# A change to a kernel

A Trainium2 kernel in Tile. Each change is traced through the code before it is run; then its result is given, and at the end why.

## The inputs

The reference program's inputs, by name, type and shape:

~~~text
L0_attn_inputs: float32 [8, 1024, 128]
L0_attn_ln_gamma: float32 [128]
L0_attn_ln_beta: float32 [128]
L0_attn_Wq: float32 [16, 16]
L0_attn_bq: float32 [16]
L0_attn_Wk: float32 [16, 16]
L0_attn_bk: float32 [16]
L0_attn_Wv: float32 [16, 16]
L0_attn_bv: float32 [16]
L0_attn_Wp: float32 [16, 16]
L0_attn_u_bias: float32 [8, 16]
L0_attn_v_bias: float32 [8, 16]
L0_attn_Wo: float32 [128, 128]
L0_attn_bo: float32 [128]
L0_ffn_Wr1: float32 [128, 64]
L0_ffn_br1: float32 [64]
L0_ffn_ln_scale: float32 [64]
L0_ffn_ln_bias: float32 [64]
L0_ffn_Wr2: float32 [64, 8]
L0_ffn_br2: float32 [8]
L0_ffn_W1: float32 [8, 128, 1024]
L0_ffn_b1: float32 [8, 1024]
L0_ffn_W2: float32 [8, 512, 128]
L0_ffn_b2: float32 [8, 128]
~~~

## The kernel

This version passes the check below. Parts that the changes do not touch are left out, as marked.

~~~python
import math
# ... lines 2 to 13 stand in the diff
PSUM = bass.MemoryType.PSUM
P = 128
NB, S, D = 8, 1024, 128
H, DH = 8, 16
HG = 4
NG = H // HG
NT = S // P
NTT = NB * NT
QB = 512
NQ = S // QB
TQ = QB // P
# ... lines 25 to 30 stand in the diff
C_SEL4, C_SELD, C_BM, C_ONE = 1280, 1284, 1288, 1296
C_END = 1297
def _constants():
    div = np.exp(np.arange(0, D, 2, dtype=np.float32) * np.float32(-math.log(10000.0) / D))
    w = div.astype(np.float64)
    cst = np.zeros((P, C_END))
    tab_c = np.ones((P, NG, S + 1))
    tab_s = np.zeros((P, NG, S + 1))
    tab_p = np.zeros((P, NG, S))
    pos = np.arange(S + 1, dtype=np.float64)
    for j in range(HG):
        r = 32 * j
        cst[r:r + DH, C_SEL4 + j] = 1.0
        cst[r + DH, C_SELD + j] = 1.0
        cst[r + DH:r + 32, C_ONE] = 1.0
    for h in range(H):
        g, j = divmod(h, HG)
        cst[DH * h:DH * h + DH, C_BM + h] = 1.0
        for d in range(DH):
            cst[DH * h + d, C_PPAD + 128 * g + 32 * j + d] = 1.0
        for f in range(DH // 2):
            wf = w[DH // 2 * h + f]
            a, b = DH * h + 2 * f, DH * h + 2 * f + 1
            ra, rb = 32 * j + DH + 2 * f, 32 * j + DH + 2 * f + 1
            for kind, delta in ((0, S - 1), (2, -1)):
                base = C_RPAD + 512 * g + 128 * kind
                c, s = math.cos(delta * wf), math.sin(delta * wf)
                cst[a, base + ra], cst[b, base + ra] = c, -s
                cst[a, base + rb], cst[b, base + rb] = s, c
                base += 128
                cst[a, base + rb], cst[b, base + rb] = c, -s
                cst[a, base + ra], cst[b, base + ra] = s, c
            tab_c[ra, g] = tab_c[rb, g] = np.cos(pos * wf)
            tab_s[ra, g] = np.sin(pos * wf)
            tab_s[rb, g] = -np.sin(pos * wf)
            tab_p[ra, g] = np.sin(pos[:S] * wf)
# ... lines 67 to 80 stand in the diff
    while live:
        for item in list(live):
            for _ in range(item[1]):
                try:
                    next(item[0])
                except StopIteration:
                    live.remove(item)
                    break
@with_exitstack
def kernel_body(ctx: ExitStack, tc: tile.TileContext, a: dict, out: bass.AP):
    nc = tc.nc
# ... lines 92 to 97 stand in the diff
    ident = keep.tile([P, P], F32, name="ident")
# ... lines 99 to 112 stand in the diff
    r1 = keep.tile([P, NTT], F32, name="r1")
    def rsqrt(pool, r, var, eps, tag):
        v = pool.tile([P, NTT], F32, name=f"rv_{tag}", tag="rs_v")
        nc.vector.tensor_scalar(v, var, float(eps), None, ALU.add)
        s = pool.tile([P, NTT], F32, name=f"rs_{tag}", tag="rs_s")
        nc.scalar.activation(s, v, AF.Sqrt)
        nc.vector.reciprocal(r, s)
        nc.vector.tensor_tensor(s, r, r, ALU.mult)
        nc.vector.tensor_tensor(s, s, v, ALU.mult)
        nc.vector.tensor_scalar(s, s, -0.5, 1.5, ALU.mult, ALU.add)
        nc.vector.tensor_tensor(r, r, s, ALU.mult)
    def moments(pool, mv, src, n):
        st = pool.tile([P, 6], F32, name=f"st_{n}", tag="bnst")
        nc.vector.bn_stats(st, src)
        nc.vector.bn_aggr(mv[:, n, :], st)
    def col(mv, k):
        return mv[:, :, k:k + 1].rearrange("p n o -> p (n o)")
    with ExitStack() as at:
        acst = at.enter_context(tc.tile_pool(name="acst", bufs=1))
        ps_sc = at.enter_context(tc.tile_pool(name="ps_sc", bufs=2, space=PSUM))
        ps_ms = at.enter_context(tc.tile_pool(name="ps_ms", bufs=3, space=PSUM))
        ps_av = at.enter_context(tc.tile_pool(name="ps_av", bufs=1, space=PSUM))
        def wide(name):
            return ps_sc.tile([P, 2, QB], F32, name=name, tag="sc")
        def bank(name):
            return ps_ms.tile([P, QB], F32, name=name, tag="ms")
        cst = acst.tile([P, C_END], F32, name="cst")
        nc.scalar.dma_start(cst, a["cst"])
        tabc = acst.tile([P, NG, S + 1], F32, name="tabc")
        tabs = acst.tile([P, NG, S + 1], F32, name="tabs")
        tabp = acst.tile([P, NG, S], F32, name="tabp")
        gb = acst.tile([P, 2], F32, name="gb")
        sel4 = cst[:, C_SEL4:C_SEL4 + HG]
        seld = cst[:, C_SELD:C_SELD + HG]
        onecol = cst[:, C_ONE:C_ONE + 1]
        identb = acst.tile([P, P], BF16, name="identb")
        make_identity(nc, identb)
        def mask(name, width, base, chan, step):
            m = acst.tile([P, width], BF16, name=name)
            nc.gpsimd.memset(m, 0.0)
            nc.gpsimd.affine_select(out=m, in_=m, compare_op=ALU.is_ge, fill=BIG, base=base,
                                    pattern=[[step, width]], channel_multiplier=chan)
            return m
        mu = mask("mu", P + 1, -2, -1, 1)
        ml = mask("ml", P, 0, 1, -1)
        wq_p = [acst.tile([P, HG, 32], F32, name=f"wq_p{g}") for g in range(NG)]
        wk_p = [acst.tile([P, HG, 32], F32, name=f"wk_p{g}") for g in range(NG)]
        wv_p = [acst.tile([P, HG, 32], F32, name=f"wv_p{g}") for g in range(NG)]
        wo_p = [acst.tile([P, D], F32, name=f"wo_p{g}") for g in range(NG)]
        wc = [acst.tile([P, 4, P], F32, name=f"wc{g}") for g in range(NG)]
        bias = [acst.tile([P, 6], F32, name=f"bias{g}") for g in range(NG)]
        bv_bc = acst.tile([P, HG, 32], F32, name="bv_bc")
        with tc.tile_pool(name="setup", bufs=1) as sp:
            small = sp.tile([DH, 4, DH], F32, name="small")
            for i, n in enumerate(("Wq", "Wk", "Wv", "Wp")):
                nc.scalar.dma_start(small[:, i, :], a[n])
            sb = sp.tile([DH, 3], F32, name="sb")
            for i, n in enumerate(("bq", "bk", "bv")):
                nc.scalar.dma_start(sb[:, i:i + 1], a[n].rearrange("(p o) -> p o", o=1))
            rep = sp.tile([DH, P], F32, name="rep")
            nc.scalar.dma_start(rep, a["rep"])
            uv = sp.tile([P, 2], F32, name="uv")
            for i, n in enumerate(("u_bias", "v_bias")):
                nc.scalar.dma_start(uv[:, i:i + 1], a[n].rearrange("h (d o) -> (h d) o", o=1))
            for i, n in enumerate(("ln_gamma", "ln_beta")):
                nc.scalar.dma_start(gb[:, i:i + 1], a[n].rearrange("(p o) -> p o", o=1))
            row = sp.tile([1, DH + DR + NE], F32, name="row")
            nc.scalar.dma_start(row[:, 0:DH], a["bv"].rearrange("(o p) -> o p", o=1))
            nc.scalar.dma_start(row[:, DH:DH + DR], a["br1"].rearrange("(o p) -> o p", o=1))
            nc.scalar.dma_start(row[:, DH + DR:], a["br2"].rearrange("(o p) -> o p", o=1))
            for g in range(NG):
                nc.vector.memset(wo_p[g], 0.0)
                for j in range(HG):
                    h = HG * g + j
                    nc.scalar.dma_start(wo_p[g][32 * j:32 * j + DH, :], a["Wo"][DH * h:DH * h + DH, :])
# ... lines 188 to 205 stand in the diff
            rp = sp.tile([P, 67], F32, name="rp")
            nc.vector.tensor_copy(rp, pr[:, 0:67])
            pb = bank("pb")
            nc.tensor.matmul(pb[:, 0:DH + DR + NE], lhsT=ones[0:1, :], rhs=row, start=True, stop=True)
            nc.vector.tensor_copy(rows_bc, pb[:, 0:DH + DR + NE])
            nc.vector.memset(bv_bc, 1.0)
            nc.vector.tensor_copy(bv_bc[:, :, 0:DH], rows_bc[:, 0:DH].unsqueeze(1).to_broadcast([P, HG, DH]))
            def blocks(dst, i, h0, n):
                nc.vector.tensor_tensor(
                    dst,
                    rp[:, DH * i:DH * i + DH].unsqueeze(1).to_broadcast([P, n, DH]),
                    cst[:, C_BM + h0:C_BM + h0 + n].unsqueeze(2).to_broadcast([P, n, DH]),
                    ALU.mult,
                )
            for g in range(NG):
                for i, t in ((0, wq_p[g]), (1, wk_p[g]), (2, wv_p[g])):
                    nc.vector.memset(t, 0.0)
                    blocks(t[:, :, 0:DH], i, HG * g, HG)
            wq_b = sp.tile([P, H, DH], F32, name="wq_b")
            blocks(wq_b, 0, 0, H)
            wp_b = sp.tile([P, H, DH], F32, name="wp_b")
            blocks(wp_b, 3, 0, H)
            pt = bank("pt")
            nc.tensor.transpose(pt[:, 0:P], wq_b.rearrange("p h d -> p (h d)"), ident)
            wqT = sp.tile([P, P], F32, name="wqT")
            nc.vector.tensor_copy(wqT, pt[:, 0:P])
            bcol = sp.tile([P, 2], F32, name="bcol")
            nc.vector.tensor_tensor(bcol, uv, rp[:, 64:65].to_broadcast([P, 2]), ALU.add)
            for g in range(NG):
                ppad = cst[:, C_PPAD + P * g:C_PPAD + P * g + P]
                pg = bank(f"pg{g}")
                nc.tensor.matmul(pg, lhsT=wp_b.rearrange("p h d -> p (h d)"),
                                 rhs=cst[:, C_RPAD + 512 * g:C_RPAD + 512 * g + 512], start=True, stop=True)
                gm = sp.tile([P, 4, P], F32, name=f"gm{g}")
                nc.vector.tensor_copy(gm.rearrange("p k c -> p (k c)"), pg)
                pm = bank(f"pm{g}")
                nc.tensor.matmul(pm, lhsT=wqT, rhs=gm.rearrange("p k c -> p (k c)"), start=True, stop=True)
                nc.vector.tensor_copy(wc[g].rearrange("p k c -> p (k c)"), pm)
                nc.vector.tensor_tensor(wc[g][:, 0, :], wc[g][:, 0, :], wq_p[g].rearrange("p j c -> p (j c)"), ALU.add)
                pc = bank(f"pc{g}")
                for k in range(4):
                    nc.tensor.matmul(pc[:, k:k + 1], lhsT=gm[:, k, :], rhs=bcol[:, 1:2], start=True, stop=(k % 2 == 1))
                    if k % 2 == 0:
                        nc.tensor.matmul(pc[:, k:k + 1], lhsT=ppad, rhs=bcol[:, 0:1], start=False, stop=True)
# ... lines 250 to 260 stand in the diff
            r1b = sp.tile([P, NTT], F32, name="r1b")
            rsqrt(sp, r1, col(mv1, 1), 1e-5, "a")
            nc.vector.tensor_tensor(var2, r1, r1, ALU.mult)
# ... lines 264 to 269 stand in the diff
        def normed(pool, b, mean, r, name):
            sl = slice(b * NT, (b + 1) * NT)
            t = pool.tile([P, NT, D], F32, name=name, tag="xn")
            nc.gpsimd.tensor_tensor(t, xall[:, sl, :], mean[:, sl].unsqueeze(2).to_broadcast([P, NT, D]), ALU.subtract)
            nc.gpsimd.tensor_tensor(t, t, r[:, sl].unsqueeze(2).to_broadcast([P, NT, D]), ALU.mult)
            return t
        def prepare(b):
            xn = normed(ap1, b, col(mv1, 0), r1, f"xn{b}")
            pt = wide(f"xt{b}")
            flat = pt.rearrange("p c q -> p (c q)")
            for n in range(NT):
                nc.tensor.transpose(flat[:, n * P:(n + 1) * P], xn[:, n, :], ident)
            xt = ap2.tile([P, S + 1], F32, name=f"xT{b}", tag="xT")
            nc.scalar.activation(xt[:, 0:S], flat, AF.Identity, bias=gb[:, 1:2], scale=gb[:, 0:1])
            nc.gpsimd.memset(xt[:, S:S + 1], 0.0)
            return xt
        def flat(t):
            return t.rearrange("p j c -> p (j c)")
        def spread(src, name):
            nb = ap1.tile([P, QB], F32, name=f"nb_{name}", tag="nb")
            nc.vector.tensor_copy(nb.rearrange("p (n x) -> p n x", x=32), src.unsqueeze(2).to_broadcast([P, TQ * HG, 32]))
            ps = bank(name)
            for n in range(TQ):
                nc.tensor.transpose(ps[:, n * P:(n + 1) * P], nb[:, n * P:(n + 1) * P], ident)
            return ps
        def project(b, g, xt, s):
            u = f"{b}_{g}"
            ql = ap2.tile([P, S], F32, name=f"ql{u}", tag="ql")
            qu = ap2.tile([P, S], F32, name=f"qu{u}", tag="qu")
            ka = ap2.tile([P, S], F32, name=f"ka{u}", tag="ka")
            vt = ap2.tile([P, S + 1], F32, name=f"vt{u}", tag="vt")
            va = ap2.tile([P, NT, P], F32, name=f"va{u}", tag="va")
            bd = ap2.tile([P, NT, HG], F32, name=f"bd{u}", tag="bd")
            s.update(ql=ql, qu=qu, ka=ka, vt=vt, va=va, bd=bd)
            bs = bias[g]
            for hf in range(NQ):
                c0 = hf * QB
                for up, dst in ((0, ql), (1, qu)):
                    k, o = 2 * up, c0 + up
                    pq = wide(f"pq{u}_{hf}_{up}")
                    if up:
                        nc.tensor.matmul(pq[:, 0, :], lhsT=flat(wq_p[g]), rhs=xt[:, c0:c0 + QB], start=True, stop=False)
                    nc.tensor.matmul(pq[:, 0, :], lhsT=wc[g][:, k, :], rhs=xt[:, o:o + QB], start=not up, stop=True)
                    nc.tensor.matmul(pq[:, 1, :], lhsT=wc[g][:, k + 1, :], rhs=xt[:, o:o + QB], start=True, stop=True)
                    t1 = ap1.tile([P, QB], F32, name=f"t1{u}_{hf}_{up}", tag="t1")
                    t2 = ap1.tile([P, QB], F32, name=f"t2{u}_{hf}_{up}", tag="t2")
                    nc.vector.scalar_tensor_tensor(t1, pq[:, 0, :], bs[:, k:k + 1], tabc[:, g, o:o + QB], ALU.add, ALU.mult)
                    nc.vector.scalar_tensor_tensor(t2, pq[:, 1, :], bs[:, k + 1:k + 2], tabs[:, g, o:o + QB], ALU.add, ALU.mult)
                    nc.gpsimd.tensor_tensor(dst[:, c0:c0 + QB], t1, t2, ALU.add)
                    yield
                pk = wide(f"pk{u}_{hf}")
                nc.tensor.matmul(pk[:, 0, :], lhsT=flat(wk_p[g]), rhs=xt[:, c0:c0 + QB], start=True, stop=True)
                nc.tensor.matmul(pk[:, 1, :], lhsT=flat(wv_p[g]), rhs=xt[:, c0:c0 + QB], start=True, stop=True)
                nc.vector.scalar_tensor_tensor(ka[:, c0:c0 + QB], pk[:, 0, :], bs[:, 4:5], tabp[:, g, c0:c0 + QB], ALU.add, ALU.add)
                nc.scalar.activation(vt[:, c0:c0 + QB], pk[:, 1, :], AF.Identity, bias=bs[:, 5:6])
                yield
            nc.gpsimd.memset(vt[:, S:S + 1], 0.0)
            pd = ap1.tile([P, S], F32, name=f"pd{u}", tag="pd")
            nc.gpsimd.tensor_tensor(pd[:, 0:S - 1], ql[:, 0:S - 1], ka[:, 1:S], ALU.mult)
            nc.gpsimd.memset(pd[:, S - 1:S], BIG)
            pv = wide(f"pv{u}").rearrange("p c (n x) -> p (c n) x", x=P)
            for n in range(NT):
                nc.tensor.matmul(pv[:, n, :], lhsT=xt[:, n * P:(n + 1) * P], rhs=flat(wv_p[g]), start=True, stop=True)
            nc.vector.tensor_tensor(va, pv, flat(bv_bc).unsqueeze(1).to_broadcast([P, NT, P]), ALU.add)
            yield
            pb_ = bank(f"pb{u}")
            for n in range(NT):
                nc.tensor.matmul(pb_[:, n * HG:(n + 1) * HG], lhsT=pd[:, n * P:(n + 1) * P], rhs=sel4, start=True, stop=True)
            nc.vector.tensor_copy(flat(bd), pb_[:, 0:NT * HG])
            yield
        def attend(b, g, s):
            u = f"{b}_{g}"
            ql, qu, ka, vt, va, bd = (s[k] for k in ("ql", "qu", "ka", "vt", "va", "bd"))
            neg = ap2.tile([P, NT, HG], F32, name=f"neg{u}", tag="neg")
            avs = {}
            def score(qt, j):
                r, qc = slice(32 * j, 32 * j + 32), slice(qt * P, qt * P + P)
                dg = bank(f"dg{u}_{qt}_{j}")[:, 0:P]
                t = wide(f"sc{u}_{qt}_{j}")
                above = []
                for c in range(NQ):
# ... lines 351 to 359 left out
                    if hi > lo:
                        above.append((c, lo, hi, k0 + lo - qt * P))
# ... lines 362 to 366 left out
                mx = ap3.tile([P, 3], F32, name=f"mx{u}_{qt}_{j}", tag="mx")
                nc.vector.tensor_reduce(mx[:, 0:1], dg, AX.X, ALU.max)
                nc.vector.tensor_reduce(mx[:, 1:2], tf, AX.X, ALU.max)
                nc.vector.tensor_copy(mx[:, 2:3], bd[:, qt, j:j + 1])
                nm = neg[:, qt, j:j + 1]
                nc.vector.tensor_reduce(nm, mx, AX.X, ALU.max, negate=True)
                et = ap3.tile([P, S], F32, name=f"et{u}_{qt}_{j}", tag="et")
                ed = ap3.tile([P, P], F32, name=f"ed{u}_{qt}_{j}", tag="ed")
                nc.scalar.activation(ed, dg, AF.Exp, bias=nm)
                nc.scalar.activation(et, tf, AF.Exp, bias=nm)
                nc.gpsimd.tensor_tensor(et[:, qc], et[:, qc], ed, ALU.add)
                return qt, j, et
            def turn(qt, j, et):
                eT = ap3.tile([P, NT, P], F32, name=f"eT{u}_{qt}_{j}", tag="eT")
                for c in range(NQ):
                    ps = bank(f"tp{u}_{qt}_{j}_{c}")
                    for n in range(TQ):
                        k = c * QB + n * P
                        nc.tensor.transpose(ps[:, n * P:(n + 1) * P], et[:, k:k + P], ident)
                    dst = eT[:, c * TQ:(c + 1) * TQ, :].rearrange("p n q -> p (n q)")
                    if c == 0:
                        nc.scalar.copy(dst, ps)
                    else:
                        nc.vector.tensor_copy(dst, ps)
                return qt, j, eT
            def weigh(qt, j, eT):
                q, n = divmod(qt, TQ)
                if (n, j) == (0, 0):
                    avs[q] = ps_av.tile([P, QB], F32, name=f"av{u}_{q}", tag="av")
                o = avs[q][32 * j:32 * j + 32, n * P:(n + 1) * P]
                for kt in range(NT):
                    nc.tensor.matmul(o, lhsT=va[:, kt, 32 * j:32 * j + 32], rhs=eT[:, kt, :],
                                     start=(kt == 0), stop=(kt == NT - 1))
                return q if (n, j) == (TQ - 1, HG - 1) else None
            def close(q):
                q0, t0 = q * QB, q * TQ
                eb = ap2.tile([P, TQ * HG], F32, name=f"eb{u}_{q}", tag="eb")
                nc.vector.tensor_tensor(eb, flat(bd[:, t0:t0 + TQ, :]), flat(neg[:, t0:t0 + TQ, :]), ALU.add)
                nc.scalar.activation(eb, eb, AF.Exp)
                ctxt = ap2.tile([P, QB], F32, name=f"cx{u}_{q}", tag="cx")
                nc.vector.tensor_tensor(ctxt, spread(eb, f"sb{u}_{q}"), vt[:, q0 + 1:q0 + 1 + QB], ALU.mult)
                nc.vector.tensor_tensor(ctxt, avs[q], ctxt, ALU.add)
                yield
                pn = bank(f"pn{u}_{q}")
                for n in range(TQ):
                    nc.tensor.matmul(pn[:, n * HG:(n + 1) * HG], lhsT=ctxt[:, n * P:(n + 1) * P], rhs=seld, start=True, stop=True)
                rd = ap2.tile([P, TQ * HG], F32, name=f"rd{u}_{q}", tag="rd")
                nc.vector.reciprocal(rd, pn[:, 0:TQ * HG])
                yield
                nc.vector.tensor_tensor(ctxt, ctxt, spread(rd, f"sr{u}_{q}"), ALU.mult)
                yield
                po = bank(f"po{u}_{q}").rearrange("p (n e) -> p n e", e=D)
                for n in range(TQ):
                    nc.tensor.matmul(po[:, n, :], lhsT=ctxt[:, n * P:(n + 1) * P], rhs=wo_p[g], start=True, stop=True)
                t0 = b * NT + q * TQ
                nc.vector.tensor_tensor(xall[:, t0:t0 + TQ, :], po, xall[:, t0:t0 + TQ, :], ALU.add)
                if g == NG - 1:
                    for n in range(t0, t0 + TQ):
                        moments(ap3, mv2, xall[:, n, :], n)
                yield
            scored, turned, closing = [], [], []
            steps = [(qt, j) for qt in range(NT) for j in range(HG)]
            for i in range(len(steps) + 3):
                if i < len(steps):
                    scored.append(score(*steps[i]))
                if i >= 3:
                    q = weigh(*turned.pop(0))
                    if q is not None:
                        closing.append(close(q))
                if 2 <= i < len(steps) + 2:
                    turned.append(turn(*scored.pop(0)))
                if closing and next(closing[0], 0) == 0:
                    closing.pop(0)
                yield
            for c in closing:
                for _ in c:
                    yield
        units = [(b, g) for b in range(NB) for g in range(NG)]
        xts = {0: prepare(0)}
        state = {n: {} for n in units}
        _interleave((project(0, 0, xts[0], state[0, 0]), 1))
        for i, (b, g) in enumerate(units):
            work = [(attend(b, g, state[b, g]), 4)]
            if i + 1 < len(units):
                nb_, ng = units[i + 1]
                if nb_ not in xts:
                    xts[nb_] = prepare(nb_)
# ... lines 454 to 485 stand in the diff
        rh = rk.tile([P, NTT], F32, name="rh")
        rsqrt(rk, rh, col(mvh, 1), 1e-6, "d")
        lg = rk.tile([P, NTT, NE], F32, name="lg")
        for b in range(NB):
            sl = slice(b * NT, (b + 1) * NT)
            hb = hs[:, sl, :]
            nc.gpsimd.tensor_tensor(hb, hb, col(mvh, 0)[:, sl].unsqueeze(2).to_broadcast([P, NT, DR]), ALU.subtract)
            nc.gpsimd.tensor_tensor(hb, hb, rh[:, sl].unsqueeze(2).to_broadcast([P, NT, DR]), ALU.mult)
            pt = ps_w.tile([P, S], F32, name=f"ht{b}", tag="w")
            for n in range(NT):
                nc.tensor.transpose(pt[0:DR, n * P:(n + 1) * P], hs[:, b * NT + n, :], ident)
            hT = r2p.tile([DR, S], F32, name=f"hT{b}", tag="hT")
            nc.scalar.activation(hT, pt[0:DR, :], AF.Gelu_apprx_tanh, bias=lns[:, 1:2], scale=lns[:, 0:1])
            pl = ps_n.tile([P, NT, NE], F32, name=f"pl{b}", tag="n")
            for n in range(NT):
                nc.tensor.matmul(pl[:, n, :], lhsT=hT[:, n * P:(n + 1) * P], rhs=wr2_sb, start=True, stop=True)
            nc.vector.tensor_tensor(lg[:, sl, :], pl, rows_bc[:, DH + DR:].unsqueeze(1).to_broadcast([P, NT, NE]), ALU.add)
        def over(t):
            return t.unsqueeze(2).to_broadcast([P, NTT, NE])
# ... lines 505 to 515 stand in the diff
        def first(sel, src, m):
            nc.vector.tensor_reduce(m, src, AX.X, ALU.max)
            nc.vector.tensor_tensor(tt, src, over(m), ALU.is_equal)
# ... lines 519 to 585 stand in the diff
    import concourse.bacc as bacc
# ... lines 587 to 592 stand in the diff
        arrays[f"in_{n}"] = v
        aps[n] = nc.dram_tensor(f"in_{n}", v.shape, mybir.dt.from_np(v.dtype), kind="ExternalInput").ap()
    out = nc.dram_tensor("out_0", (NB, S, D), F32, kind="ExternalOutput").ap()
    with tile.TileContext(nc) as tc:
        kernel_body(tc, aps, out)
    r = run_bass_kernel_spmd(nc, [arrays], core_ids=[0])
    return r.results[0]["out_0"]
~~~

## The check

Each version is built for the chip and then run in the instruction-level simulator with its race detector on. The run must end, and the outputs must be finite and agree with the reference within bounds. A version can fail by a data race, a semaphore race, a deadlock, NaN or inf, wrong values, a read of memory that it has not written, or a refusal by the build. The simulator fills memory that was never written with NaN and refuses most reads of bytes that still belong to an earlier tile. Tile gives a tile its slot at its first write; tiles of one tag take their slots in the order in which the code first writes them, while other ready work may be reordered; a deadlock over slots is found when the kernel is built.

## Change 1, to the kernel above

~~~diff
--- before.py
+++ after.py
@@ -2,12 +2,14 @@
 from contextlib import ExitStack
 import numpy as np
 import concourse.bass as bass
+import concourse.bass_types as bass_types
 import concourse.tile as tile
 from concourse import mybir
 from concourse.masks import make_identity
 from concourse._compat import with_exitstack
 F32 = mybir.dt.float32
 BF16 = mybir.dt.bfloat16
+I32 = mybir.dt.int32
 AF = mybir.ActivationFunctionType
 ALU = mybir.AluOpType
 AX = mybir.AxisListType
@@ -25,6 +27,13 @@
 NE, FF = 8, 512
 NFC = FF // P
 DR = 64
+BT = 256
+HB = BT // P
+NPAIR = 2 * NB * S
+NBLK = NPAIR // BT + NE - 1
+REG = NB * S
+XW = D + 2
+WW = 2 * FF + NFC * D + 2 * NFC + 1
 SCALE = 1.0 / math.sqrt(D)
 BIG = -1.0e30
 C_PPAD, C_RPAD = 0, 256
@@ -67,14 +76,11 @@
             tab_p[rb, g] = np.cos(pos[:S] * wf)
     tab_c *= SCALE
     tab_s *= SCALE
-    sel8 = np.zeros((NE, NE, P))
-    for e in range(NE):
-        sel8[e, e] = 1.0
     rep = np.zeros((DH, P))
     for h in range(H):
         rep[np.arange(DH), DH * h + np.arange(DH)] = 1.0
     rev = np.tile(NE - np.arange(NE), (P, 1))
-    out = {"cst": cst, "tab_c": tab_c, "tab_s": tab_s, "tab_p": tab_p, "sel8": sel8, "rep": rep, "rev": rev}
+    out = {"cst": cst, "tab_c": tab_c, "tab_s": tab_s, "tab_p": tab_p, "lt": np.triu(np.ones((P, P)), 1), "rep": rep, "rev": rev}
     return {k: np.ascontiguousarray(v, dtype=np.float32) for k, v in out.items()}
 def _interleave(*gens):
     live = list(gens)
@@ -92,6 +98,9 @@
     x_v = a["inputs"].rearrange("b (n p) e -> p (b n) e", p=P)
     out_v = out.rearrange("b (n p) e -> p (b n) e", p=P)
     keep = ctx.enter_context(tc.tile_pool(name="keep", bufs=1))
+    dram = ctx.enter_context(tc.tile_pool(name="dram", bufs=1, space=bass.MemoryType.DRAM))
+    xs = dram.tile([NE * REG + P, XW], F32, name="xs")
+    ys = dram.tile([NPAIR + NBLK * BT, D], F32, name="ys")
     xall = keep.tile([P, NTT, D], F32, name="xall")
     for b in range(NB):
         nc.sync.dma_start(xall[:, b * NT:(b + 1) * NT, :], x_v[:, b * NT:(b + 1) * NT, :])
@@ -99,14 +108,11 @@
     make_identity(nc, ident)
     ones = keep.tile([P, P], F32, name="ones")
     nc.gpsimd.memset(ones, 1.0)
-    w1_sb = keep.tile([P, NE, 2 * FF], F32, name="w1_sb")
     wr1_sb = keep.tile([P, DR], F32, name="wr1_sb")
     wr2_sb = keep.tile([DR, NE], F32, name="wr2_sb")
     lns = keep.tile([DR, 2], F32, name="lns")
-    sel8 = keep.tile([NE, NE, P], F32, name="sel8")
+    lt = keep.tile([P, P], F32, name="lt")
     rev = keep.tile([P, NE], F32, name="rev")
-    b1T = keep.tile([P, NE, 2 * NFC], F32, name="b1T")
-    b2T = keep.tile([P, NE], F32, name="b2T")
     rows_bc = keep.tile([P, DH + DR + NE], F32, name="rows_bc")
     mv1 = keep.tile([P, NTT, 2], F32, name="mv1")
     mv2 = keep.tile([P, NTT, 2], F32, name="mv2")
@@ -188,18 +194,12 @@
             nc.scalar.dma_start(wo_p[0][DH:DH + 1, :], a["bo"].rearrange("(o p) -> o p", o=1))
             for t, n in ((tabc, "tab_c"), (tabs, "tab_s"), (tabp, "tab_p")):
                 nc.scalar.dma_start(t, a[n])
-            b1r = sp.tile([NE * 2 * NFC, P], F32, name="b1r")
-            nc.gpsimd.dma_start(b1r, a["b1"].rearrange("e (c f) -> (e c) f", f=P))
-            b2r = sp.tile([NE, P], F32, name="b2r")
-            nc.gpsimd.dma_start(b2r, a["b2"])
             nc.gpsimd.dma_start(wr1_sb, a["Wr1"])
             nc.gpsimd.dma_start(wr2_sb, a["Wr2"])
             for i, n in enumerate(("ln_scale", "ln_bias")):
                 nc.gpsimd.dma_start(lns[:, i:i + 1], a[n].rearrange("(p o) -> p o", o=1))
-            nc.gpsimd.dma_start(sel8, a["sel8"])
+            nc.gpsimd.dma_start(lt, a["lt"])
             nc.gpsimd.dma_start(rev, a["rev"])
-            for e in range(NE):
-                nc.gpsimd.dma_start(w1_sb[:, e, :], a["W1"][e])
             pr = bank("pr")
             nc.tensor.matmul(pr[:, 0:64], lhsT=rep, rhs=small.rearrange("p w d -> p (w d)"), start=True, stop=True)
             nc.tensor.matmul(pr[:, 64:67], lhsT=rep, rhs=sb, start=True, stop=True)
@@ -250,11 +250,6 @@
                 nc.tensor.matmul(pc[:, 4:6], lhsT=ppad, rhs=rp[:, 65:67], start=True, stop=True)
                 nc.vector.tensor_copy(bias[g], pc[:, 0:6])
                 nc.vector.tensor_tensor(bias[g][:, 5:6], bias[g][:, 5:6], onecol, ALU.add)
-            pt1 = bank("pt1")
-            nc.tensor.transpose(pt1[:, 0:64], b1r, ident[0:64, 0:64])
-            nc.tensor.transpose(pt1[:, 64:64 + NE], b2r, ident[0:NE, 0:NE])
-            nc.vector.tensor_copy(b1T.rearrange("p e c -> p (e c)"), pt1[:, 0:64])
-            nc.vector.tensor_copy(b2T, pt1[:, 64:64 + NE])
             for n in range(NTT):
                 moments(sp, mv1, xall[:, n, :], n)
             var2 = sp.tile([P, NTT], F32, name="var2")
@@ -264,6 +259,11 @@
             nc.vector.tensor_tensor(var2, var2, col(mv1, 1), ALU.mult)
             rsqrt(sp, r1b, var2, 1e-5, "b")
             nc.vector.tensor_tensor(r1, r1, r1b, ALU.mult)
+        zero = acst.tile([P, 8 * XW], F32, name="zero")
+        nc.vector.memset(zero, 0.0)
+        nc.sync.dma_start(ys[NPAIR:NPAIR + P, :], zero[:, 0:D])
+        for r0 in range(0, NE * REG, 8 * P):
+            nc.sync.dma_start(xs[r0:r0 + 8 * P, :].rearrange("(p r) x -> p (r x)", p=P), zero)
         ap1 = at.enter_context(tc.tile_pool(name="ap1", bufs=1))
         ap2 = at.enter_context(tc.tile_pool(name="ap2", bufs=2))
         ap3 = at.enter_context(tc.tile_pool(name="ap3", bufs=3))
@@ -454,32 +454,47 @@
                 work.append((project(nb_, ng, xts[nb_], state[nb_, ng]), 1))
             _interleave(*work)
     fp = ctx.enter_context(tc.tile_pool(name="fp", bufs=1))
-    w2_sb = fp.tile([P, NE, NFC, D], F32, name="w2_sb")
-    for e in range(NE):
-        nc.sync.dma_start(w2_sb[:, e, :, :], a["W2"][e].rearrange("(c f) d -> f c d", f=P))
-    xlT = fp.tile([P, NTT * P], F32, name="xlT")
-    maskT = fp.tile([NE, NTT * P], F32, name="maskT")
+    xs_v = bass_types.dram_disjoint_views(xs, 2 * NTT)
+    ys_v = bass_types.dram_disjoint_views(ys, NBLK * HB)
+    widx = fp.tile([P, NBLK], I32, name="widx")
+    xidx = fp.tile([P, NBLK, HB], I32, name="xidx")
+    yoff = fp.tile([P, NBLK, HB], I32, name="yoff")
     with ExitStack() as ro:
         rk = ro.enter_context(tc.tile_pool(name="rk", bufs=1))
         r2p = ro.enter_context(tc.tile_pool(name="r2p", bufs=2))
         ps_w = ro.enter_context(tc.tile_pool(name="ps_w", bufs=2, space=PSUM))
         ps_n = ro.enter_context(tc.tile_pool(name="ps_n", bufs=2, space=PSUM))
+        rows = rk.tile([P, NTT, 2, XW], F32, name="rows")
+        dsts = rk.tile([P, NTT, 2], I32, name="dsts")
+        nc.gpsimd.iota(dsts, pattern=[[P, NTT], [NB * S, 2]], base=0, channel_multiplier=1)
+        nc.vector.tensor_copy(rows[:, :, :, D + 1:XW].bitcast(I32), dsts.unsqueeze(3))
+        spare = rk.tile([P, XW], F32, name="spare")
+        nc.gpsimd.memset(spare, 0.0)
+        nc.sync.dma_start(xs[NE * REG:NE * REG + P, :], spare)
+        ltb = rk.tile([P, P], BF16, name="ltb")
+        nc.vector.tensor_copy(ltb, lt)
+        onesb = rk.tile([P, P], BF16, name="onesb")
+        nc.gpsimd.memset(onesb, 1.0)
+        offs = rk.tile([P, NE], F32, name="offs")
+        nc.gpsimd.iota(offs, pattern=[[REG, NE]], base=0, channel_multiplier=0, allow_small_or_imprecise_dtypes=True)
         r2 = rk.tile([P, NTT], F32, name="r2")
         rsqrt(rk, r2, col(mv2, 1), 1e-5, "c")
         hs = rk.tile([P, NTT, DR], F32, name="hs")
         mvh = rk.tile([P, NTT, 2], F32, name="mvh")
         for b in range(NB):
             sl = slice(b * NT, (b + 1) * NT)
-            xn = r2p.tile([P, NT, D], F32, name=f"yn{b}", tag="yn")
+            xn = rows[:, sl, 0, 0:D]
             nc.gpsimd.tensor_tensor(xn, xall[:, sl, :], col(mv2, 0)[:, sl].unsqueeze(2).to_broadcast([P, NT, D]), ALU.subtract)
             nc.gpsimd.tensor_tensor(xn, xn, r2[:, sl].unsqueeze(2).to_broadcast([P, NT, D]), ALU.mult)
+            nc.vector.tensor_copy(rows[:, sl, 1, 0:D], xn)
             pt = ps_w.tile([P, S], F32, name=f"yt{b}", tag="w")
             for n in range(NT):
-                nc.tensor.transpose(pt[:, n * P:(n + 1) * P], xn[:, n, :], ident)
-            nc.scalar.copy(xlT[:, b * S:(b + 1) * S], pt)
+                nc.tensor.transpose(pt[:, n * P:(n + 1) * P], rows[:, b * NT + n, 0, 0:D], ident)
+            xlT = r2p.tile([P, S], F32, name=f"xlT{b}", tag="xlT")
+            nc.scalar.copy(xlT, pt)
             ph = ps_n.tile([P, NT, DR], F32, name=f"ph{b}", tag="n")
             for n in range(NT):
-                nc.tensor.matmul(ph[:, n, :], lhsT=xlT[:, b * S + n * P:b * S + (n + 1) * P], rhs=wr1_sb, start=True, stop=True)
+                nc.tensor.matmul(ph[:, n, :], lhsT=xlT[:, n * P:(n + 1) * P], rhs=wr1_sb, start=True, stop=True)
             nc.vector.tensor_tensor(hs[:, sl, :], ph, rows_bc[:, DH:DH + DR].unsqueeze(1).to_broadcast([P, NT, DR]), ALU.add)
             for n in range(b * NT, (b + 1) * NT):
                 moments(r2p, mvh, hs[:, n, :], n)
@@ -505,11 +520,9 @@
         revb = rev.unsqueeze(1).to_broadcast([P, NTT, NE])
         ex = rk.tile([P, NTT, NE], F32, name="ex")
         tt = rk.tile([P, NTT, NE], F32, name="tt")
-        s1 = rk.tile([P, NTT, NE], F32, name="s1")
-        s2 = rk.tile([P, NTT, NE], F32, name="s2")
+        ss = [rk.tile([P, NTT, NE], F32, name=f"s{k}") for k in range(2)]
         top = rk.tile([P, NTT], F32, name="top")
-        m1 = rk.tile([P, NTT], F32, name="m1")
-        m2 = rk.tile([P, NTT], F32, name="m2")
+        ms = [rk.tile([P, NTT], F32, name=f"m{k}") for k in range(2)]
         nc.vector.tensor_reduce(top, lg, AX.X, ALU.max)
         nc.vector.tensor_tensor(lg, lg, over(top), ALU.subtract)
         nc.scalar.activation(ex, lg, AF.Exp)
@@ -519,67 +532,181 @@
             nc.vector.tensor_tensor(tt, tt, revb, ALU.mult)
             nc.vector.tensor_reduce(top, tt, AX.X, ALU.max)
             nc.vector.tensor_tensor(sel, tt, over(top), ALU.is_equal)
-        first(s1, ex, m1)
-        nc.vector.scalar_tensor_tensor(lg, s1, -4.0, ex, ALU.mult, ALU.add)
-        first(s2, lg, m2)
-        nc.vector.tensor_tensor(s1, s1, s2, ALU.add)
-        nc.vector.tensor_tensor(s1, s1, ex, ALU.mult)
-        nc.vector.tensor_tensor(m1, m1, m2, ALU.add)
-        nc.vector.reciprocal(m2, m1)
-        nc.vector.tensor_tensor(s1, s1, over(m2), ALU.mult)
+        first(ss[0], ex, ms[0])
+        nc.vector.scalar_tensor_tensor(lg, ss[0], -4.0, ex, ALU.mult, ALU.add)
+        first(ss[1], lg, ms[1])
+        sel = rk.tile([P, NTT + 1, NE], BF16, name="sel")
+        nc.vector.tensor_tensor(sel[:, 0:NTT, :], ss[0], ss[1], ALU.add)
+        nc.vector.memset(sel[:, NTT:NTT + 1, :], 0.0)
+        nc.vector.tensor_tensor(top, ms[0], ms[1], ALU.add)
+        nc.vector.reciprocal(top, top)
+        for k in range(2):
+            nc.vector.tensor_tensor(rows[:, :, k, D:D + 1], ms[k].unsqueeze(2), top.unsqueeze(2), ALU.mult)
+        slot = rk.tile([P, NTT, 2], I32, name="slot")
         for b in range(NB):
-            pt = ps_w.tile([P, S], F32, name=f"mt{b}", tag="w")
+            b0 = b * NT
+            pr = ps_n.tile([P, NT + 1, NE], F32, name=f"rank{b}", tag="n")
+            nc.tensor.matmul(pr[:, 0:NT, :], lhsT=ltb, rhs=sel[:, b0:b0 + NT, :], start=True, stop=False)
+            nc.tensor.matmul(pr[:, NT, :], lhsT=ltb, rhs=sel[:, NTT, :], start=False, stop=False)
             for n in range(NT):
-                nc.tensor.transpose(pt[0:NE, n * P:(n + 1) * P], s1[:, b * NT + n, :], ident)
-            nc.vector.tensor_copy(maskT[:, b * S:(b + 1) * S], pt[0:NE, :])
+                nc.tensor.matmul(pr[:, n + 1:NT + 1, :], lhsT=onesb,
+                                 rhs=sel[:, b0 + n:b0 + n + 1, :].to_broadcast([P, NT - n, NE]),
+                                 start=False, stop=(n == NT - 1))
+            pos = r2p.tile([P, NT + 1, NE], F32, name=f"pos{b}", tag="pos")
+            nc.vector.tensor_tensor(pos, pr, offs.unsqueeze(1).to_broadcast([P, NT + 1, NE]), ALU.add)
+            nc.vector.tensor_copy(offs, pos[:, NT, :])
+            for k in range(2):
+                at_ = r2p.tile([P, NT, NE], F32, name=f"at{b}_{k}", tag="at")
+                nc.vector.tensor_tensor(at_, pos[:, 0:NT, :], ss[k][:, b0:b0 + NT, :], ALU.mult)
+                af = r2p.tile([P, NT], F32, name=f"af{b}_{k}", tag="af")
+                nc.vector.tensor_reduce(af, at_, AX.X, ALU.add)
+                nc.vector.tensor_copy(slot[:, b0:b0 + NT, k], af)
+            for n in range(b0, b0 + NT):
+                for k in range(2):
+                    nc.gpsimd.indirect_dma_start(
+                        xs_v[2 * n + k], bass.IndirectOffsetOnAxis(ap=slot[:, n, k:k + 1], axis=0),
+                        rows[:, n, k, :], None)
+        def tab(pattern, name, base=0, chan=0):
+            t = rk.tile([P] + [c for _, c in pattern], F32, name=name)
+            nc.gpsimd.iota(t, pattern=pattern, base=base, channel_multiplier=chan, allow_small_or_imprecise_dtypes=True)
+            return t
+        KB = REG // BT
+        steps = tab([[0, NE], [BT, KB]], "steps")
+        eid = tab([[REG, NE]], "eid")
+        inrow = tab([[0, NBLK], [P, HB]], "inrow", 0, 1)
+        part = tab([[1, 1]], "part", 0, 1)
+        bi = tab([[1, NBLK], [0, NE]], "bi")
+        ee = tab([[0, NBLK], [1, NE]], "ee")
+        cnt = rk.tile([P, NE], F32, name="cnt")
+        nc.vector.tensor_tensor(cnt, offs, eid, ALU.subtract)
+        tk = rk.tile([P, NE, KB], F32, name="tk")
+        nc.vector.tensor_tensor(tk, cnt.unsqueeze(2).to_broadcast([P, NE, KB]), steps, ALU.is_gt)
+        nblk = rk.tile([P, NE], F32, name="nblk")
+        nc.vector.tensor_reduce(nblk, tk, AX.X, ALU.add)
+        ends = rk.tile([P, NE], F32, name="ends")
+        nc.vector.tensor_copy(ends[:, 0:1], nblk[:, 0:1])
+        for e in range(1, NE):
+            nc.vector.tensor_tensor(ends[:, e:e + 1], ends[:, e - 1:e], nblk[:, e:e + 1], ALU.add)
+        done = rk.tile([P, NBLK, NE], F32, name="done")
+        tmp = rk.tile([P, NBLK, NE], F32, name="tmp")
+        eb_ = rk.tile([P, NBLK], F32, name="eb_")
+        kb = rk.tile([P, NBLK], F32, name="kb")
+        cb = rk.tile([P, NBLK], F32, name="cb")
+        def wide_(t):
+            return t.unsqueeze(1).to_broadcast([P, NBLK, NE])
+        nc.vector.tensor_tensor(done, wide_(ends), bi, ALU.is_le)
+        nc.vector.tensor_reduce(eb_, done, AX.X, ALU.add)
+        nc.vector.tensor_tensor(done, done, wide_(nblk), ALU.mult)
+        nc.vector.tensor_reduce(kb, done, AX.X, ALU.add)
+        nc.vector.tensor_tensor(kb, bi[:, :, 0], kb, ALU.subtract)
+        nc.vector.tensor_tensor(tmp, eb_.unsqueeze(2).to_broadcast([P, NBLK, NE]), ee, ALU.is_equal)
+        nc.vector.tensor_tensor(tmp, tmp, wide_(cnt), ALU.mult)
+        nc.vector.tensor_reduce(cb, tmp, AX.X, ALU.add)
+        nc.vector.tensor_scalar(kb, kb, float(BT), None, ALU.mult)
+        rel = rk.tile([P, NBLK, HB], F32, name="rel")
+        ok = rk.tile([P, NBLK, HB], F32, name="ok")
+        def halves(t):
+            return t.unsqueeze(2).to_broadcast([P, NBLK, HB])
+        nc.vector.tensor_tensor(rel, inrow, halves(kb), ALU.add)
+        nc.vector.tensor_tensor(ok, rel, halves(cb), ALU.is_lt)
+        unused = tab([[BT, NBLK], [P, HB]], "unused", NPAIR, 1)
+        nc.vector.scalar_tensor_tensor(unused, ok, 0.0, unused, ALU.is_equal, ALU.mult)
+        nc.vector.tensor_copy(yoff, unused)
+        nc.vector.tensor_scalar(cb, eb_, float(REG), part, ALU.mult, ALU.subtract)
+        nc.vector.tensor_tensor(rel, rel, halves(cb), ALU.add)
+        nc.vector.tensor_scalar(rel, rel, float(-NE * REG), None, ALU.add)
+        nc.vector.tensor_tensor(rel, rel, ok, ALU.mult)
+        nc.vector.tensor_scalar(rel, rel, part, float(NE * REG), ALU.add, ALU.add)
+        nc.vector.tensor_copy(xidx, rel)
+        nc.vector.tensor_scalar(eb_, eb_, float(NE - 1), float(P), ALU.min, ALU.mult)
+        nc.vector.tensor_scalar(widx, eb_, part, None, ALU.add)
+    wp = ctx.enter_context(tc.tile_pool(name="wp", bufs=3))
     f2 = ctx.enter_context(tc.tile_pool(name="f2", bufs=2))
     f3 = ctx.enter_context(tc.tile_pool(name="f3", bufs=3))
     ps_h = ctx.enter_context(tc.tile_pool(name="ps_h", bufs=4, space=PSUM))
+    ps_x = ctx.enter_context(tc.tile_pool(name="ps_x", bufs=1, space=PSUM))
     ps_y = ctx.enter_context(tc.tile_pool(name="ps_y", bufs=2, space=PSUM))
-    ps_m = ctx.enter_context(tc.tile_pool(name="ps_m", bufs=2, space=PSUM))
-    TB = 512
-    NTB = NTT * P // TB
-    accs = {}
-    def finish(t, e, gt):
-        mb = ps_m.tile([P, TB], F32, name=f"mb{t}_{e}", tag="m")
-        nc.tensor.matmul(mb, lhsT=sel8[:, e, :], rhs=maskT[:, t * TB:(t + 1) * TB], start=True, stop=True)
-        ms = f2.tile([P, TB], F32, name=f"ms{t}_{e}", tag="ms")
-        nc.scalar.copy(ms, mb)
-        y = ps_y.tile([P, TB], F32, name=f"y{t}_{e}", tag="y")
+    ps_t = ctx.enter_context(tc.tile_pool(name="ps_t", bufs=1, space=PSUM))
+    def fetch(i):
+        wb = wp.tile([P, WW], F32, name=f"wb{i}", tag="wb")
+        nc.gpsimd.indirect_dma_start(wb, None, a["wx"], bass.IndirectOffsetOnAxis(ap=widx[:, i:i + 1], axis=0))
+        xb = wp.tile([P, HB, XW], F32, name=f"xb{i}", tag="xb")
+        for k in range(HB):
+            nc.gpsimd.indirect_dma_start(xb[:, k, :], None, xs, bass.IndirectOffsetOnAxis(ap=xidx[:, i, k:k + 1], axis=0))
+        return wb, xb
+    def turn_in(i, xb):
+        pt = ps_x.tile([P, BT], F32, name=f"xp{i}", tag="x")
+        for k in range(HB):
+            nc.tensor.transpose(pt[:, k * P:(k + 1) * P], xb[:, k, 0:D], ident)
+        xt = f2.tile([P, BT], F32, name=f"xt{i}", tag="xt")
+        nc.vector.tensor_copy(xt, pt)
+        return xt
+    W2_0, B1_0 = 2 * FF, 2 * FF + NFC * D
+    B2_0 = B1_0 + 2 * NFC
+    def hidden(i, wb, xt):
+        gt = f2.tile([P, NFC, BT], F32, name=f"gt{i}", tag="gt")
         for c in range(NFC):
-            nc.tensor.matmul(y, lhsT=w2_sb[:, e, c, :], rhs=gt[:, c, :], start=(c == 0), stop=(c == NFC - 1))
-        if e == 0:
-            accs[t] = f2.tile([P, TB], F32, name=f"acc{t}", tag="acc")
-            nc.vector.scalar_tensor_tensor(accs[t], y, b2T[:, e:e + 1], ms, ALU.add, ALU.mult)
-        else:
-            ty = f2.tile([P, TB], F32, name=f"ty{t}_{e}", tag="ty")
-            nc.vector.scalar_tensor_tensor(ty, y, b2T[:, e:e + 1], ms, ALU.add, ALU.mult)
-            nc.gpsimd.tensor_tensor(accs[t], accs[t], ty, ALU.add)
-        if e == NE - 1:
-            po = ps_m.tile([P, TB], F32, name=f"fo{t}", tag="m")
-            for n in range(TB // P):
-                nc.tensor.transpose(po[:, n * P:(n + 1) * P], accs[t][:, n * P:(n + 1) * P], ident)
-            ot = f2.tile([P, TB // P, D], F32, name=f"ot{t}", tag="ot")
-            sl = slice(t * (TB // P), (t + 1) * (TB // P))
-            nc.vector.tensor_tensor(ot, po.rearrange("p (n e) -> p n e", e=D), xall[:, sl, :], ALU.add)
-            nc.sync.dma_start(out_v[:, sl, :], ot)
-    waiting = None
-    for t in range(NTB):
-        xb = xlT[:, t * TB:(t + 1) * TB]
-        for e in range(NE):
-            gt = f2.tile([P, NFC, TB], F32, name=f"gt{t}_{e}", tag="gt")
-            for c in range(NFC):
-                p2 = ps_h.tile([P, TB], F32, name=f"p2{t}_{e}_{c}", tag="h")
-                nc.tensor.matmul(p2, lhsT=w1_sb[:, e, FF + c * P:FF + (c + 1) * P], rhs=xb, start=True, stop=True)
-                p1 = ps_h.tile([P, TB], F32, name=f"p1{t}_{e}_{c}", tag="h")
-                nc.tensor.matmul(p1, lhsT=w1_sb[:, e, c * P:(c + 1) * P], rhs=xb, start=True, stop=True)
-                gl = f3.tile([P, TB], F32, name=f"gl{t}_{e}_{c}", tag="gl")
-                nc.scalar.activation(gl, p2, AF.Gelu_apprx_tanh, bias=b1T[:, e, NFC + c:NFC + c + 1])
-                nc.vector.scalar_tensor_tensor(gt[:, c, :], p1, b1T[:, e, c:c + 1], gl, ALU.add, ALU.mult)
-            if waiting is not None:
-                finish(*waiting)
-            waiting = (t, e, gt)
-    finish(*waiting)
+            ph = ps_h.tile([P, 2, BT], F32, name=f"h{i}_{c}", tag="h")
+            nc.tensor.matmul(ph[:, 1, :], lhsT=wb[:, FF + c * P:FF + (c + 1) * P], rhs=xt, start=True, stop=True)
+            nc.tensor.matmul(ph[:, 0, :], lhsT=wb[:, c * P:(c + 1) * P], rhs=xt, start=True, stop=True)
+            gl = f3.tile([P, BT], F32, name=f"gl{i}_{c}", tag="gl")
+            nc.scalar.activation(gl, ph[:, 1, :], AF.Gelu_apprx_tanh, bias=wb[:, B1_0 + NFC + c:B1_0 + NFC + c + 1])
+            nc.vector.scalar_tensor_tensor(gt[:, c, :], ph[:, 0, :], wb[:, B1_0 + c:B1_0 + c + 1], gl, ALU.add, ALU.mult)
+        return gt
+    def result(i, wb, xb, gt):
+        y = ps_y.tile([P, BT], F32, name=f"y{i}", tag="y")
+        for c in range(NFC):
+            nc.tensor.matmul(y, lhsT=wb[:, W2_0 + c * D:W2_0 + (c + 1) * D], rhs=gt[:, c, :], start=(c == 0), stop=(c == NFC - 1))
+        yb = f2.tile([P, BT], F32, name=f"yb{i}", tag="yb")
+        nc.scalar.activation(yb, y, AF.Identity, bias=wb[:, B2_0:B2_0 + 1])
+        return i, xb, yb
+    def send(i, xb, yb):
+        pt = ps_t.tile([P, HB, D], F32, name=f"yp{i}", tag="t")
+        for k in range(HB):
+            nc.tensor.transpose(pt[:, k, :], yb[:, k * P:(k + 1) * P], ident)
+        yo = f3.tile([P, HB, D], F32, name=f"yo{i}", tag="yo")
+        nc.vector.tensor_tensor(yo, pt, xb[:, :, D:D + 1].to_broadcast([P, HB, D]), ALU.mult)
+        to = f3.tile([P, HB], I32, name=f"to{i}", tag="to")
+        nc.vector.tensor_tensor(to.unsqueeze(2), xb[:, :, D + 1:XW].bitcast(I32), yoff[:, i, :].unsqueeze(2), ALU.add)
+        for k in range(HB):
+            nc.gpsimd.indirect_dma_start(
+                ys_v[HB * i + k], bass.IndirectOffsetOnAxis(ap=to[:, k:k + 1], axis=0),
+                yo[:, k, :], None)
+    got = {i: fetch(i) for i in range(2)}
+    xts = {0: turn_in(0, got[0][1])}
+    gts, ybs = {}, {}
+    for i in range(NBLK + 2):
+        if i < NBLK:
+            gts[i] = hidden(i, got[i][0], xts.pop(i))
+            if i + 1 < NBLK:
+                xts[i + 1] = turn_in(i + 1, got[i + 1][1])
+        if 1 <= i <= NBLK:
+            ybs[i - 1] = result(i - 1, *got.pop(i - 1), gts.pop(i - 1))
+        if 2 <= i:
+            send(*ybs.pop(i - 2))
+        if i + 2 < NBLK:
+            got[i + 2] = fetch(i + 2)
+    fin = ctx.enter_context(tc.tile_pool(name="fin", bufs=2))
+    for b in range(NB):
+        sl = slice(b * NT, (b + 1) * NT)
+        yk = []
+        for k in range(2):
+            t = fin.tile([P, NT, D], F32, name=f"yk{b}_{k}", tag=f"yk{k}")
+            r0 = k * NB * S + b * S
+            (nc.sync, nc.scalar)[k].dma_start(t, ys[r0:r0 + S, :].rearrange("(n p) e -> p n e", p=P))
+            yk.append(t)
+        nc.gpsimd.tensor_tensor(yk[0], yk[0], xall[:, sl, :], ALU.add)
+        nc.vector.tensor_tensor(yk[1], yk[1], yk[0], ALU.add)
+        nc.sync.dma_start(out_v[:, sl, :], yk[1])
+def _expert_rows(w1, w2, b1, b2):
+    w1, w2, b1, b2 = (np.asarray(v, np.float32) for v in (w1, w2, b1, b2))
+    parts = [
+        w1,
+        w2.reshape(NE, NFC, P, D).transpose(0, 2, 1, 3).reshape(NE, P, NFC * D),
+        b1.reshape(NE, 2 * NFC, P).transpose(0, 2, 1),
+        b2[:, :, None],
+    ]
+    return np.concatenate(parts, axis=2).reshape(NE * P, WW)
 _ATTN = ["inputs", "ln_gamma", "ln_beta", "Wq", "bq", "Wk", "bk", "Wv", "bv", "Wp", "u_bias", "v_bias", "Wo", "bo"]
 _FFN = ["Wr1", "br1", "ln_scale", "ln_bias", "Wr2", "br2", "W1", "b1", "W2", "b2"]
 def kernel(**inputs):
@@ -587,6 +714,7 @@
     from concourse.bass_utils import run_bass_kernel_spmd
     nc = bacc.Bacc("TRN2", target_bir_lowering=False, num_devices=1)
     given = {n: inputs[f"L0_attn_{n}"] for n in _ATTN} | {n: inputs[f"L0_ffn_{n}"] for n in _FFN} | _constants()
+    given["wx"] = _expert_rows(*(given.pop(n) for n in ("W1", "W2", "b1", "b2")))
     arrays, aps = {}, {}
     for n, v in given.items():
         v = np.ascontiguousarray(v)
~~~

### Trace

1. The diff, hunk by hunk.
 - Imports and constants: BT=256, HB=2, NPAIR=16384, NBLK=64+7=71, REG=8192, XW=130, WW=1024+512+8+1=1545.
 - `_constants`: `sel8` goes, `lt` (strict upper triangle) comes.
 - Pool `dram`: `xs` [65664,130], `ys` [34560,128].
 - `keep`: `w1_sb`, `sel8`, `b1T`, `b2T` go, `lt` comes. Setup loses their loads and `pt1`.
 - `zero` in `acst`, with DMAs into `ys` and `xs`.
 - Router: disjoint views, `rows`, `dsts`, `spare`, `ltb`, `onesb`, `offs`; `xlT` becomes a per-batch tile.
 - Top-2: ranks in PSUM tag "n", scatters, block tables `xidx`, `yoff`, `widx`.
 - Expert loop over 71 blocks with pools wp, f2, f3, ps_h, ps_x, ps_y, ps_t; final combine from `ys`.
 - Host: `_expert_rows` builds `wx`.

2. Removed names. `sel8`, `b1T`, `b2T`, `w1_sb`, `w2_sb`, `maskT`, `s1`, `m1` had readers only in the replaced FFN and top-2 lines. `given.pop(n) for n in ("W1", "W2", "b1", "b2")` removes four inputs whose loads are also gone. Names repeat (`xt0` in PSUM and again in f2), but `moments` already reuses `st_0` across three pools, so a repeated name is not refused. Closed.

3. Zero fill. r0 runs 0, 1024, ..., 64512; each destination is viewed as [128, 8*130=1040], the shape of `zero`. The spare rows 65536..65663 come from `spare`, [128,130]. `ys[16384:16512]` takes `zero[:,0:128]`. Shapes agree, and every row of `xs` gets written.

4. Row contents. `dsts` = p + 128n + 8192k, maximum 16383, which survives an fp32 conversion (the Trainium skill states that integers on VectorE are exact below 2^24). Columns 0..127 come from the two Pool ops for k=0 and from `tensor_copy(rows[:, sl, 1, 0:D], xn)` for k=1. Column 128 comes from `ms[k]*top`, column 129 from `dsts`. All 130 columns are written before a scatter. The weight m_k/(m0+m1) equals the old masked expression.

5. Rank accumulation in one bank. `pr` is [P,9,8], 288 bytes. The first matmul, `start=True`, writes columns 0..63 and clears the bits of the whole bank. Does the matmul into `pr[:, NT, :]` with `start=False` add to stale data? The PSUM page says a matmul without `first_mm` overwrites where the bit is clear, so columns 64..71 become 0. Trip n=0 adds totals to slots 1..8, n=3 to 4..8, n=7 to 8 only, on set bits. `lt[p,i]=1` for i>p yields the count of earlier tokens. One group is open in the bank at a time. The products are 0/1 in bf16 and the sum is fp32, so exact. Closed by that bit rule.

6. Offsets. `offs` starts at 8192e; `pos[:, NT, :]` is offs plus the batch total on all partitions, copied back to `offs` after `pos` is formed. Slots are distinct for every (token, k), since the two experts of a token differ through `-4.0*ss[0]`. Each slot is below 65536. No repeated index in a scatter.

7. Block tables. `nblk` counts 256k < cnt over 32 values, the ceiling. The total of ceilings is at most 64 + floor(8*255/256) = 71 = NBLK. Trial: cnt0=300 gives nblk0=2. Block 0: eb=0, kb=0. Block 1: kb=256, `rel` = 256+128k+p, valid below 300, so k=0, p<44. Then `cb` = eb*8192 - p, `rel` = 256+128k, minus 65536, times ok, plus p plus 65536: valid gives 256+p, invalid 65536+p. A block past the end has eb=8, `cb`=0 from the equality sum, so ok is 0 everywhere. `cb` is reused only after `ok` is taken. `widx` = min(eb,7)*128+p, below 1024.

8. Output rows. Invalid rows read `spare`: destination bits 0, weight 0, data 0. `yoff` puts them at 16384+256i+128k+p, at most 34559, the last row of `ys`. Valid rows have yoff 0 and go to 8192k+token. Every row 0..16383 is written once, and the combine reads `r0 = k*NB*S + b*S` with "(n p)", the same numbering. No unwritten read.

9. Expert weights. `wx` row 128e+p holds w1[e,p,:], then w2[e,128c+p,d] at 1024+128c+d, then b1 chunks at 1536, b2 at 1544. `B1_0`=1536 and `B2_0`=1544 match; the gelu half uses chunk NFC+c as before. (y+b2)*weight is the old formula.

10. PSUM. Expert phase: 4 + 1 + 2 + 1 = 8 banks. `ph` is exactly 2 KiB, so both halves share a bank: does PE write `ph[:, 0, :]` while ScalarE reads `ph[:, 1, :]`? Tile serializes same-bank accesses of two engines within a tensor. The second `start=True` clears only bits; the first half's data stays. Router: 4+2 banks.

11. Space. `rows` is 66560 bytes, `hs` 16384, the logits and selections about 12 KiB, tables about 16 KiB, r2p about 17 KiB, `keep` about 36 KiB: some 165 KiB, against about 208 usable. In attention 37 KiB leave `keep` and 4160 bytes arrive. Closed.

12. Slot cycle in the expert loop. `xb` has 3 slots. xb3 is fetched at i=1, and xb0 is last read by `send(0)` at i=2, after `turn_in(3)` in code. In strict code order PE would wait at `turn_in(3)` for xb3, which waits for xb0, whose reader waits for the transposes of `send(0)` further on: a cycle. Do the tags force that order? `turn_in(3)` writes tags x and xt; `send(0)` writes t, yo, to, each first of its tag. `send(0)` needs yb0, from `result(0)` at i=1, which uses wb0 and gt0, and besides it xb0 and `yoff`, both available earlier. Nothing of it depends on xb3, so it is ready work and may be placed ahead of the blocked `turn_in(3)`. Middle trip i=30: xb32 needs `send(29)`, which needs `result(29)` at i=30; yb29 needs `send(27)`, earlier. Pool issues the xb32 gather before the scatter of `send(29)`, but xb29 is freed by DVE reads, not by that scatter. Last trips fetch nothing from i=69 on. It closes, though only through the reordering.

13. DRAM order. Scatters go through `xs_v`, gathers read `xs`; scatters go through `ys_v`, the combine reads `ys`. The scatters are disjoint by steps 6 and 8, so the views' promise is true. The zero fill and `spare` write the parent. Whether parent and views are ordered is decided inside `dram_disjoint_views`, which is not printed; the DMA page gives no order between DMAs without a completion wait. The printed lines show no misuse, as the reads name the parent itself.

14. Legality. Indirect DMAs issue from Pool, no PSUM operand reaches Pool or DMA, and [P,1] scalars are per-partition fp32. iota steps reach 8192, and fp32 values 65663 at most.

15. Weighing. No certain fault appears. The riskiest access is the gather from `xs` after scatters through views, with the xb slot order second; the latter closes by the readiness of `send(0)`, the former rests on Tile tracking the parent. The forecast is a pass, with a DRAM race or a slot deadlock as the remaining risks.

Verdict before the run: it passes the check (chance of passing: 70 in 100).

### Result

The version passed the check. It also gave the right result on a Trainium2 chip.

## Why change 1 passed

A near version failed with a data race:

~~~text
RaceCondition: Single-core race (core 0)
WRITE(ys_61) without proper synchronization with prior op WRITE(ys_61) that updates DMASW0_49 to 384, but this WRITE only waited on DMASW0_49 >= 368. Both are SDMA packets (numbered per (queue, engine) ring, over the whole run, in the order their producers registered them): prior is packet #184 on SWDGE queue 0 (qPoolDynamic) engine 5; current is packet #185 on SWDGE queue 0 (qPoolDynamic) engine 5: same ring (engine 5), but no packet from #184 up to (not including) #185 carries DMB or WB, and a bit on the later packet itself orders nothing before it. Remedy: DMB or WB on the earlier packet (o [cut]
[cut]
~~~

From that version to this one (the hunks that bear on the fault; one other is left out):

~~~diff
--- before.py
+++ after.py
@@ -101,5 +101,5 @@
     dram = ctx.enter_context(tc.tile_pool(name="dram", bufs=1, space=bass.MemoryType.DRAM))
     xs = dram.tile([NE * REG + P, XW], F32, name="xs")
-    ys = dram.tile([NPAIR + P, D], F32, name="ys")
+    ys = dram.tile([NPAIR + NBLK * BT, D], F32, name="ys")
     xall = keep.tile([P, NTT, D], F32, name="xall")
     for b in range(NB):
@@ -458,4 +459,5 @@
     widx = fp.tile([P, NBLK], I32, name="widx")
     xidx = fp.tile([P, NBLK, HB], I32, name="xidx")
+    yoff = fp.tile([P, NBLK, HB], I32, name="yoff")
     with ExitStack() as ro:
         rk = ro.enter_context(tc.tile_pool(name="rk", bufs=1))
@@ -469,5 +471,4 @@
         spare = rk.tile([P, XW], F32, name="spare")
         nc.gpsimd.memset(spare, 0.0)
-        nc.gpsimd.iota(spare[:, D + 1:XW].bitcast(I32), pattern=[[0, 1]], base=NPAIR, channel_multiplier=1)
         nc.sync.dma_start(xs[NE * REG:NE * REG + P, :], spare)
         ltb = rk.tile([P, P], BF16, name="ltb")
@@ -609,4 +610,7 @@
         nc.vector.tensor_tensor(rel, inrow, halves(kb), ALU.add)
         nc.vector.tensor_tensor(ok, rel, halves(cb), ALU.is_lt)
+        unused = tab([[BT, NBLK], [P, HB]], "unused", NPAIR, 1)
+        nc.vector.scalar_tensor_tensor(unused, ok, 0.0, unused, ALU.is_equal, ALU.mult)
+        nc.vector.tensor_copy(yoff, unused)
         nc.vector.tensor_scalar(cb, eb_, float(REG), part, ALU.mult, ALU.subtract)
         nc.vector.tensor_tensor(rel, rel, halves(cb), ALU.add)
@@ -663,7 +667,9 @@
         yo = f3.tile([P, HB, D], F32, name=f"yo{i}", tag="yo")
         nc.vector.tensor_tensor(yo, pt, xb[:, :, D:D + 1].to_broadcast([P, HB, D]), ALU.mult)
+        to = f3.tile([P, HB], I32, name=f"to{i}", tag="to")
+        nc.vector.tensor_tensor(to.unsqueeze(2), xb[:, :, D + 1:XW].bitcast(I32), yoff[:, i, :].unsqueeze(2), ALU.add)
         for k in range(HB):
             nc.gpsimd.indirect_dma_start(
-                ys_v[HB * i + k], bass.IndirectOffsetOnAxis(ap=xb[:, k, D + 1:XW].bitcast(I32), axis=0),
+                ys_v[HB * i + k], bass.IndirectOffsetOnAxis(ap=to[:, k:k + 1], axis=0),
                 yo[:, k, :], None)
     got = {i: fetch(i) for i in range(2)}
~~~

The easiest place to break was the scatter of results. `dram_disjoint_views(ys, NBLK * HB)` hands each scatter its own view, so the code promises that no two scatters name the same row.

Lanes that carry a token keep that promise: `dsts` holds 128n + p + 8192k, unique per (token, k). Unused lanes keep it through `tab([[BT, NBLK], [P, HB]], "unused", NPAIR, 1)`, masked by `ok` and added in `to`. Their rows are 16384 + 256i + 128k + p, at most 34559, inside the 34560 rows of `ys`.

The near version took the target straight from column 129, and `spare` held `base=NPAIR, channel_multiplier=1` there. Every unused lane p therefore went to row 16384 + p, whatever i and k were.

Its message reports two WRITEs to `ys_61`. The later waited only for 368 while the earlier brings the semaphore to 384, and both ran on one ring with no barrier bit between them. In the printed code only the scatters in `send` write `ys` from the Pool queue, and lanes with a token never share a row, so the pair is two scatters with unused lanes; the message does not name the blocks.

The deciding rule is the code's own promise of disjoint views. The Trainium skill agrees that DMAs on one engine and queue are not ordered without a completion wait.

The trace in hindsight. The forecast was right. Step 8 decided it: it put unused lanes at 16384+256i+128k+p, the distinctness that the near version lacked, and step 13 tied it to the views' promise.

Step 11: "37 KiB leave `keep`" is wrong. 32768 + 4096 + 256 + 32 = 37152 bytes, about 36.3 KiB, and besides the 4160 bytes of `zero` the 512 bytes of `lt` arrive; the margin is unaffected. Step 14 is wrong that fp32 values are 65663 at most: that bounds the final index, but with 64 blocks in use block 70 forms 65536 + 1536 + 128 = 67200 in `rel` before the mask, still far below 2^24. The other recounted figures hold: 71 blocks, last row 34559, 8 banks, 66560 bytes for `rows`.

Step 13 left the order between parent and views to unprinted code, and step 12 relied on `send(0)` being placed ahead of `turn_in(3)`. The pass settles both doubts for this build and for the simulator's detector. The chip run shows a right result only.

To carry over. When scatters are declared disjoint through separate views, compute the target row of the padding lanes too, across every block and half, because a shared dump row breaks the promise even if its contents are never used.
